# A change to a kernel

A Trainium2 kernel in Tile for eight cores. Each change is traced through the code before it is run; then its result is given, and at the end why.

## The inputs

From the reference program:

~~~python
kernel_name = 'mk_adaln_d1_jaxref_r4_8b40f5'
~~~

The reference program's inputs, by name, type and shape, before any split over the cores:

~~~text
L0_attn_x: bfloat16 [4, 1024, 256]
L0_attn_Wq: bfloat16 [256, 256]
L0_attn_bq: bfloat16 [256]
L0_attn_Wk: bfloat16 [256, 256]
L0_attn_bk: bfloat16 [256]
L0_attn_Wv: bfloat16 [256, 256]
L0_attn_bv: bfloat16 [256]
L0_ffn_gate_w: bfloat16 [256, 8]
L0_ffn_dense_1_w: bfloat16 [8, 1024, 256]
L0_ffn_dense_1_b: bfloat16 [8, 1024]
L0_ffn_dense_2_w: bfloat16 [8, 256, 512]
L0_ffn_dense_2_b: bfloat16 [8, 256]
L0_c: bfloat16 [4, 256]
L0_wmod: bfloat16 [256, 1536]
~~~

## The kernel

This version passes the check below. Lines that stand in the diff are not repeated here, as marked.

~~~python
import numpy as np
import ml_dtypes
from concourse import mybir
import concourse.bass as bass
from concourse.libnrt import ArmIdentity, PhysicalAddress, get_dma_mask_from_physical
BF = mybir.dt.bfloat16
F32 = mybir.dt.float32
F16 = mybir.dt.float16
U16 = mybir.dt.uint16
U32 = mybir.dt.uint32
I32 = mybir.dt.int32
A = mybir.ActivationFunctionType
OP = mybir.AluOpType
AX = mybir.AxisListType
C = 168
NS = 8 * C
GROUPS = [[0, 1, 2, 3, 4], [5, 6, 7]]
CORES = [list(range(8))]
def input_shard_spec():
    return {
        "L0_attn_x": (("core_a", "core_b"), "hbm", None),
        "L0_c": (("core_a", "core_b"), None),
        "L0_ffn_dense_1_w": ("core_a", ("core_b", "hbm"), None),
        "L0_ffn_dense_2_w": ("core_a", None, ("core_b", "hbm")),
    }
def _bf_consts():
    e = np.arange(256)
    f = np.arange(129)
    ang = 2 * np.pi * np.outer(e, f) / 256.0
    Fm = np.zeros((256, 260))
    Fm[:, 0:129] = np.cos(ang)
    Fm[:, 129] = np.cos(ang[:, 1])
    Fm[:, 130:259] = -np.sin(ang)
    Fm[:, 130] = 0.0
    Fm[:, 258] = 0.0
    Fm[:, 259] = -np.sin(ang[:, 1])
    d = np.arange(256)
    IA = 2 * np.cos(2 * np.pi * np.outer(np.arange(128), d) / 256.0)
    IA[0] = 1.0
    IB = -2 * np.sin(2 * np.pi * np.outer(np.arange(128), d) / 256.0)
    IB[0] = (-1.0) ** d
    IF = np.stack([IA, IB]) / 256.0
    p = np.arange(128)
    tri = (p[:, None] <= p[None, :]).astype(float)
    tris = (p[:, None] < p[None, :]).astype(float)
    io = np.tile(1.0 + np.repeat(np.arange(C), 8)[None, :], (128, 1))
    bf = ml_dtypes.bfloat16
    return (Fm.reshape(2, 128, 260).transpose(1, 0, 2).reshape(128, 520).astype(bf),
            np.concatenate([np.eye(128), tri, tris], axis=1).astype(bf),
            IF.transpose(1, 0, 2).reshape(128, 512).astype(bf), io.astype(bf))
def _h_consts():
    p = np.arange(128)
    b16 = (p[:, None] % 16 == p[None, :] % 16).astype(float)
    oj = (p[:, None] // 16 == np.arange(8)[None, :]).astype(float)
    return np.concatenate([b16, oj], axis=1).astype(np.float16)
def _f_consts():
    io8 = np.arange(8)
    ce = np.zeros((2, 8))
    inn = np.zeros((2, 8))
    zz = np.zeros((2, 8))
    for g, es in enumerate(GROUPS):
        for i, e in enumerate(es):
            ce[g, e] = i * C - len(es) * C
            inn[g, e] = 1.0
        zz[g] = len(es) * C
# ... lines 66 to 76 stand in the diff
    rank = arm.logical % 8
    dst = PhysicalAddress.from_phys(phys[0], node_id=arm.node_id_4)
    if rank == 0:
        return rank, dst, [bin(get_dma_mask_from_physical(phys[r], phys[0])).count("1") for r in range(1, 8)]
    return rank, dst, get_dma_mask_from_physical(phys[rank], phys[0])
def kernel(tc, ins, outs):
    nc = tc.nc
    x = ins["L0_attn_x"]
    with (
        tc.sbuf_pool(name="const", bufs=1) as cp,
        tc.sbuf_pool(name="work", bufs=2) as wp,
        tc.psum_pool(name="ps", bufs=1) as ps,
    ):
        def bank(shape, tag, dt=F32):
            n = int(np.prod(shape[1:]))
            t = ps.tile([128, 512 if dt == F32 else 1024], dt, name="bank%d" % tag, tag="bank%d" % tag)
            v = t[:shape[0], :n]
            if len(shape) == 3:
                v = v.rearrange("p (a b) -> p a b", a=shape[1])
            return v
        nc.scalar.preload_act_table_set("natural_log_exp_and_others")
        pid = nc.gpsimd.partition_id()
        c0, c1, c2, c3 = _bf_consts()
        xt = cp.tile([128, 4, 256], BF, name="xt")
        nc.sync.dma_start(out=xt[:], in_=x[0].rearrange("(t p) d -> p t d", p=128))
        cF = cp.tile([128, 520], BF, name="cF")
        nc.scalar.dma_start(out=cF[:], in_=nc.inline_tensor(c0, name="cFd")[:])
        wq = cp.tile([128, 3, 2, 256], BF, name="wq")
        rows = cp.tile([44, 256], BF, name="rows")
        for i, n in enumerate(["bq", "bk", "bv"]):
            nc.scalar.dma_start(out=rows[i:i + 1, :], in_=ins["L0_attn_" + n][None, :])
        nc.scalar.dma_start(out=rows[3:4, :], in_=ins["L0_c"][:, :])
        cb = cp.tile([128, 384], BF, name="cb")
        nc.sync.dma_start(out=cb[:], in_=nc.inline_tensor(c1, name="cbd")[:])
        for i, n in enumerate(["Wq", "Wk", "Wv"]):
            nc.sync.dma_start(out=wq[:, i], in_=ins["L0_attn_" + n][:, :].rearrange("(k p) d -> p k d", p=128))
        wm = cp.tile([128, 2, 1536], BF, name="wm")
        wmv = ins["L0_wmod"][:, :].rearrange("(k p) m -> p k m", p=128)
        nc.scalar.dma_start(out=wm[:, :, 0:512], in_=wmv[:, :, 0:512])
        nc.gpsimd.dma_start(out=rows[4:12, :], in_=ins["L0_ffn_dense_2_b"][:, :])
        nc.gpsimd.dma_start(out=rows[12:44, :], in_=ins["L0_ffn_dense_1_b"][:, :].rearrange("e (j c) -> (e j) c", c=256))
        w1 = cp.tile([128, 4, 2, 256], BF, name="w1")
        nc.scalar.dma_start(out=w1[:], in_=ins["L0_ffn_dense_1_w"][:, :, :].rearrange("e (f g) d -> f e g d", g=2))
        w2 = cp.tile([128, 4, 2, 128], BF, name="w2")
        nc.sync.dma_start(out=w2[:], in_=ins["L0_ffn_dense_2_w"][:, :, :].rearrange("e (t p) f -> p e t f", p=128))
        nc.sync.dma_start(out=wm[:, :, 512:1536], in_=wmv[:, :, 512:1536])
        IFt = cp.tile([128, 512], BF, name="IFt")
        nc.sync.dma_start(out=IFt[:], in_=nc.inline_tensor(c2, name="IFd")[:])
        iot = cp.tile([128, 8 * C], BF, name="iot")
        nc.sync.dma_start(out=iot[:], in_=nc.inline_tensor(c3, name="iotd")[:])
        gw = cp.tile([128, 2, 8], BF, name="gw")
        nc.gpsimd.dma_start(out=gw[:], in_=ins["L0_ffn_gate_w"][:, :].rearrange("(t p) e -> p t e", p=128))
        hc = cp.tile([128, 136], F16, name="hc")
# ... lines 130 to 138 stand in the diff
        tris = cb[:, 256:384]
        IFc = IFt[:].rearrange("p (k f) -> p k f", k=2)
        iota1 = iot[:].rearrange("p (c e) -> p c e", e=8)
        b16 = hc[:, 0:128]
        oj = hc[:, 128:136]
        io8 = fc[:, 0:8]
        ceg = fc[:, 8:24].rearrange("p (g e) -> p g e", g=2)
        ing = fc[:, 24:40].rearrange("p (g e) -> p g e", g=2)
# ... lines 147 to 152 stand in the diff
        nc.vector.memset(eps8[:], 1e-8)
        tiny = cp.tile([128, 1], F32, name="tiny")
        nc.vector.memset(tiny[:], 1e-19)
        st1 = cp.tile([128, 4, 6], F32, name="st1")
        mv1 = cp.tile([128, 4, 2], F32, name="mv1")
        for t in range(4):
            nc.vector.bn_stats(out=st1[:, t], in_=xt[:, t])
        for t in range(4):
            nc.vector.bn_aggr(out=mv1[:, t], in_=st1[:, t])
        def rstd_of(mv, n, nm):
            l = wp.tile([128, n], F32, name="lnv" + nm)
            r = cp.tile([128, n], F32, name="rstd" + nm)
            nc.scalar.activation(l[:], mv, A.Ln, bias=eps5[:])
            nc.scalar.activation(r[:], l[:], A.Exp, scale=-0.5)
            return r
        rp = bank([128, 24], 6, BF)
        for k in range(2):
            nc.tensor.transpose(rp[:, 12 * k:12 * k + 12], rows[0:12, 128 * k:128 * k + 128], ident[0:12, 0:12])
        rT = cp.tile([128, 2, 12], BF, name="rT")
        nc.vector.tensor_copy(out=rT[:], in_=rp.rearrange("p (k a) -> p k a", k=2))
        rp2 = bank([128, 2, 44], 7, BF)
        for g in range(2):
            nc.tensor.transpose(rp2[:, g], rows[0:44, g:256:2], ident[0:44, 0:44])
        b1c = cp.tile([128, 2, 32], F32, name="b1c")
        nc.vector.tensor_copy(out=b1c[:], in_=rp2[:, :, 12:44])
        b1v = cp.tile([128, 32], F32, name="b1v")
        nc.vector.tensor_scalar(out=b1v[:], in0=b1c[:, 1], scalar1=1.0, scalar2=None, op0=OP.add)
        sc = cp.tile([128, 2], BF, name="sc")
        scn = cp.tile([128, 2], F32, name="scn")
        sce = cp.tile([128, 2], F32, name="sce")
        nc.vector.tensor_scalar(out=scn[:], in0=rT[:, :, 3], scalar1=-1.0, scalar2=80.0, op0=OP.mult, op1=OP.min)
        nc.scalar.activation(sce[:], scn[:], A.Exp)
        nc.vector.tensor_scalar(out=sce[:], in0=sce[:], scalar1=1.0, scalar2=None, op0=OP.add)
        nc.vector.reciprocal(out=scn[:], in_=sce[:])
        nc.vector.tensor_tensor(out=sc[:], in0=scn[:], in1=rT[:, :, 3], op=OP.mult)
        rstd1 = rstd_of(mv1[:, :, 1], 4, "a")
        xn = cp.tile([128, 4, 256], BF, name="xn")
        for t in range(4):
            nc.vector.tensor_scalar(out=xn[:, t], in0=xt[:, t], scalar1=mv1[:, t, 0:1], scalar2=rstd1[:, t:t + 1],
                                    op0=OP.subtract, op1=OP.mult)
        Aw = cp.tile([128, 3, 2, 260], BF, name="Aw")
        for j in range(3):
            for dt in range(2):
                pa = bank([128, 260], (2 * j + dt) % 4)
                for k in range(2):
                    nc.tensor.matmul(pa, lhsT=wq[:, j, k, 128 * dt:128 * dt + 128], rhs=Fm[:, k], start=k == 0, stop=k == 1)
                if (j + dt) % 2:
                    nc.scalar.copy(Aw[:, j, dt], pa)
                else:
                    nc.vector.tensor_copy(out=Aw[:, j, dt], in_=pa)
        brow = cp.tile([1, 3, 260], BF, name="brow")
        for j in range(3):
            pb = bank([1, 260], 4 + j % 2)
            for k in range(2):
# ... lines 207 to 213 stand in the diff
                        nc.tensor.matmul(pmn[:, 2 * i + dt:2 * i + dt + 1],
                                         lhsT=wm[:, k, 256 * ch + 128 * dt:256 * ch + 128 * dt + 128],
                                         rhs=sc[:, k:k + 1], start=k == 0, stop=k == 1)
            m = cp.tile([128, len(chunks), 2], F32, name="mod" + nm)
            nc.vector.tensor_copy(out=m[:], in_=pmn.rearrange("p (a b) -> p a b", b=2))
            return m
        m1 = modcols([0, 1], "a")
        ca1 = cp.tile([128, 2], F32, name="ca1")
        nc.vector.tensor_scalar(out=ca1[:], in0=m1[:, 1], scalar1=1.0, scalar2=None, op0=OP.add)
        hT = cp.tile([128, 2, 512], BF, name="hT")
        pt = bank([128, 2, 512], 6, BF)
        for t in range(4):
            for dt in range(2):
# ... lines 227 to 238 stand in the diff
                if j == 2:
                    nc.vector.tensor_copy(out=z[:, j], in_=pz)
                else:
# ... lines 242 to 283 stand in the diff
                    nc.tensor.transpose(pw[:, o:o + 128], w1[:, i, g, 128 * dt:128 * dt + 128], ident)
            for t in range(2):
                nc.tensor.transpose(pw[:, 512 + 128 * t:640 + 128 * t], w2[:, i, t], ident)
            nc.vector.tensor_copy(out=wsend[:, i, 0:512], in_=pw[:, 0:512])
            nc.scalar.mul(wsend[:, i, 512:768], pw[:, 512:768], 1.0 / 1.702)
        for i in range(4):
            wtrans(i)
        def wgather(pieces):
            with tc.collective(replica_groups=CORES, shared_outs=[wr[:, i] for i in pieces], sems=len(pieces)) as cc:
                incs = [cc.remote_dma_broadcast_einops(wr[:, i], wsend[:, i], remote_sem=cc.sems[n], repeat="R p f -> S p R f")
                        for n, i in enumerate(pieces)]
# ... lines 295 to 322 stand in the diff
        mk = cp.tile([128, 4, 8], BF, name="mk")
        v8 = cp.tile([128, 4, 8], F32, name="v8")
# ... lines 325 to 394 stand in the diff
        ok = cp.tile([128, 4, 8], F32, name="ok")
        nc.gpsimd.tensor_scalar(out=ok[:], in0=pos[:], scalar1=float(C), scalar2=None, op0=OP.is_lt)
        s4 = [128, 4, 8]
        sl = cp.tile([128, 2, 2, 4], F32, name="sl")
        for g in range(2):
            va = cp.tile(s4, F32, name="va%d" % g)
            vb = cp.tile(s4, F32, name="vb%d" % g)
            nc.gpsimd.tensor_tensor(out=va[:], in0=pos[:], in1=ceg[:, g, None, :].broadcast_to(s4), op=OP.add)
            nc.gpsimd.tensor_tensor(out=vb[:], in0=ok[:], in1=ing[:, g, None, :].broadcast_to(s4), op=OP.mult)
            nc.gpsimd.tensor_tensor(out=va[:], in0=va[:], in1=vb[:], op=OP.mult)
            tm = cp.tile([128, 2, 4, 8], F32, name="tm%d" % g)
            for k in range(2):
                nc.gpsimd.tensor_tensor(out=tm[:, k], in0=va[:], in1=oh[:, k], op=OP.mult)
            nc.vector.tensor_reduce(out=sl[:, g], in_=tm[:], axis=AX.X, op=OP.add)
        slf = cp.tile([128, 2, 8], F32, name="slf")
        nc.gpsimd.tensor_tensor(out=slf[:], in0=sl[:].rearrange("p g k t -> p g (k t)"), in1=zg, op=OP.add)
# ... lines 411 to 421 stand in the diff
            nc.gpsimd.memset(y[:, len(es) * C:], 0.0)
            ys.append(y)
        b2g = cp.tile([128, 2, 8], F32, name="b2g")
        for k in range(2):
            nc.vector.tensor_scalar(out=b2g[:, k], in0=b2c[:, k], scalar1=gbc[:, k:k + 1], scalar2=None, op0=OP.mult)
        def disp(e0, e1):
            n = (e1 - e0) * C
            pd = [bank([128, n], 6 + q) for q in range(2)]
            for dt in range(2):
# ... lines 431 to 436 stand in the diff
        def up(e):
            i, a = e % 4, e // 4
            gsb = wp.tile([128, 4, C], BF, name="gsb", bufs=3)
            vsb = wp.tile([128, 4, C], BF, name="vsb", bufs=3)
            for jp in range(2):
                pg = bank([128, 2, C], 2 * jp)
                pv = bank([128, 2, C], 2 * jp + 1)
                for g, pb in ((0, pg), (1, pv)):
                    for jj in range(2):
                        j = 2 * jp + jj
                        for dt in range(2):
                            o = (dt * 2 + g) * 128
                            nc.tensor.matmul(pb[:, jj], lhsT=wr[:, i, 4 * a + j, o:o + 128], rhs=hg[:, dt, C * e:C * e + C], start=dt == 0, stop=dt == 1)
                for jj in range(2):
                    j = 2 * jp + jj
                    nc.scalar.activation(gsb[:, j], pg[:, jj], A.Identity, bias=b1c[:, 0, 4 * e + j:4 * e + j + 1])
                    nc.vector.tensor_scalar(out=vsb[:, j], in0=pv[:, jj], scalar1=b1v[:, 4 * e + j:4 * e + j + 1], scalar2=10.0,
                                            op0=OP.add, op1=OP.min)
            nc.vector.tensor_scalar(out=gsb[:], in0=gsb[:], scalar1=9.0, scalar2=None, op0=OP.min)
            ssb = wp.tile([128, 4, C], BF, name="ssb", bufs=3)
            nc.scalar.activation(ssb[:], gsb[:], A.Silu, scale=1.702)
            hh = wp.tile([128, 4, C], BF, name="hh", bufs=3)
            if e < 5:
                nc.vector.tensor_scalar(out=vsb[:], in0=vsb[:], scalar1=-8.0, scalar2=None, op0=OP.max)
                nc.gpsimd.tensor_tensor(out=hh[:], in0=vsb[:], in1=ssb[:], op=OP.mult)
            else:
                nc.vector.scalar_tensor_tensor(out=hh[:], in0=vsb[:], scalar=-8.0, in1=ssb[:], op0=OP.max, op1=OP.mult)
            hhs[e] = hh
        def down(e):
            i, a = e % 4, e // 4
            hh = hhs.pop(e)
            g = 0 if e in GROUPS[0] else 1
            o = GROUPS[g].index(e) * C
            py = bank([128, 2, C], 4 + e % 2)
            for dt in range(2):
                for j in range(4):
                    nc.tensor.matmul(py[:, dt], lhsT=wr[:, i, 4 * a + j, 512 + 128 * dt:640 + 128 * dt], rhs=hh[:, j], start=j == 0, stop=j == 3)
            nc.scalar.activation(ys[g][:, o:o + C, 0], py[:, 0], A.Identity, bias=b2g[:, 0, e:e + 1], scale=gbc[:, 0:1])
            nc.vector.tensor_scalar(out=ys[g][:, o:o + C, 1], in0=py[:, 1], scalar1=gbc[:, 1:2], scalar2=b2g[:, 1, e:e + 1], op0=OP.mult, op1=OP.add)
        gk = [[None, None], [None, None]]
        def gather(g):
            for k in range(2):
                gt = cp.tile([128, 512, 2], BF, name="gk%d%d" % (g, k))
# ... lines 480 to 497 stand in the diff
        for t in range(4):
            pk = bank([128, 2, 256], t)
            for k in range(2):
                for dt in range(2):
                    for g in range(2):
                        nc.tensor.matmul(pk[:, k, 128 * dt:128 * dt + 128], lhsT=gk[g][k][:, 128 * t:128 * t + 128, dt], rhs=ident,
                                         start=g == 0, stop=g == 1)
            nc.vector.scalar_tensor_tensor(out=x2[:, t], in0=pk[:, 0], scalar=wk[:, 0, t:t + 1], in1=x2[:, t], op0=OP.mult, op1=OP.add)
            nc.vector.scalar_tensor_tensor(out=ot[:, t], in0=pk[:, 1], scalar=wk[:, 1, t:t + 1], in1=x2[:, t], op0=OP.mult, op1=OP.add)
        og = cp.tile([128, 4, 8, 256], BF, name="og")
        ov = outs[0][:, :, :].rearrange("b (h t p) d -> p t (b h) d", p=128, t=4)
        with tc.collective(replica_groups=CORES, shared_outs=[og[:]], sems=4) as cc:
            for arm in tc.SwitchCoreId([mybir.EngineType.Pool, mybir.EngineType.SP], n=256):
                rank, dst, masks = _route(arm)
                if rank == 0:
                    cc.wait_entry_barrier(synchronizes=[og[:]])
                for t in range(4):
                    if rank == 0:
                        cc.wait_inc(cc.sems[t], sum(masks), acquire=[og[:, t]])
                        nc.sync.dma_start(out=ov[:, t, 0], in_=ot[:, t])
                        nc.sync.dma_start(out=ov[:, t, 1:8], in_=og[:, t, 1:8])
                    else:
                        cc.remote_dma(og[:, t, rank], ot[:, t], remote_sem=cc.sems[t], pid=dst.pnc, routing_id=dst.rid,
                                      dma_engine_mask=masks)
~~~

## The check

Each version is built for the chip and then run in the instruction-level simulator with its race detector on. The run must end, and the outputs must be finite and agree with the reference within bounds. A version can fail by a data race, a semaphore race, a deadlock, NaN or inf, wrong values, a read of memory that it has not written, or a refusal by the build. The simulator fills memory that was never written with NaN and refuses most reads of bytes that still belong to an earlier tile. Tile gives a tile its slot at its first write; tiles of one tag take their slots in the order in which the code first writes them, while other ready work may be reordered; a deadlock over slots is found when the kernel is built.

## Change 1, to the kernel above

~~~diff
--- before.py
+++ after.py
@@ -66,11 +66,14 @@
     row = np.concatenate([io8, ce.reshape(-1), inn.reshape(-1), zz.reshape(-1)])
     return np.tile(row[None, :], (128, 1)).astype(np.float32)
 def _pm_consts():
-    t = np.zeros((8, 8, 128))
-    for r in range(8):
-        if r % 2 == 1:
-            t[r, r - 1, :] = 1.0
-    return t.reshape(64, 128).astype(ml_dtypes.bfloat16)
+    t = np.zeros((8, 128, 8, 4))
+    first = np.arange(128) == 0
+    for r in range(1, 8, 2):
+        t[r, :, r - 1, 0] = 1.0
+        t[r, :, r - 1, 1] = 1.0
+        t[r, :, r - 1, 2] = first
+        t[r, :, r - 1, 3] = first - 1.0
+    return t.reshape(1024, 32).astype(np.float32)
 def _route(arm):
     base = int(arm) // 8 * 8
     phys = {ArmIdentity(base + j, n=256).logical % 8: (base + j) % 128 for j in range(8)}
@@ -130,9 +133,9 @@
         nc.gpsimd.dma_start(out=hc[:], in_=nc.inline_tensor(_h_consts(), name="hcd")[:])
         fc = cp.tile([128, 56], F32, name="fc")
         nc.gpsimd.dma_start(out=fc[:], in_=nc.inline_tensor(_f_consts(), name="fcd")[:])
-        pm = cp.tile([8, 128], BF, name="pm")
+        pm = cp.tile([128, 8, 4], F32, name="pm")
         pmd = nc.inline_tensor(_pm_consts(), name="pmd")
-        nc.gpsimd.dma_start(out=pm[:], in_=pmd[bass.ds(pid * 8, 8), :])
+        nc.gpsimd.dma_start(out=pm[:].rearrange("p r c -> p (r c)"), in_=pmd[bass.ds(pid * 128, 128), :])
         Fm = cF[:].rearrange("p (k f) -> p k f", k=2)
         ident = cb[:, 0:128]
         tri = cb[:, 128:256]
@@ -147,6 +150,13 @@
         zg = fc[:, 40:56].rearrange("p (g e) -> p g e", g=2)
         ones = cp.tile([128, 128], BF, name="ones")
         nc.vector.memset(ones[:], 1.0)
+        wide = cp.tile([128, 512], BF, name="wide")
+        nc.vector.memset(wide[:], 1.0)
+        def warm(n, dep=None):
+            pw = bank([128, 512], 7)
+            for _ in range(n):
+                nc.tensor.matmul(pw, lhsT=ones[:] if dep is None else dep, rhs=wide[:], start=True, stop=True)
+        warm(8)
         eps5 = cp.tile([128, 1], F32, name="eps5")
         nc.vector.memset(eps5[:], 1e-5)
         eps8 = cp.tile([128, 1], F32, name="eps8")
@@ -207,7 +217,7 @@
                 nc.tensor.matmul(pb, lhsT=rT[:, k, j:j + 1], rhs=Fm[:, k], start=k == 0, stop=k == 1)
             nc.scalar.copy(brow[:, j], pb)
         def modcols(chunks, nm):
-            pmn = bank([128, 2 * len(chunks)], 5)
+            pmn = bank([128, 2 * len(chunks)], 3)
             for i, ch in enumerate(chunks):
                 for dt in range(2):
                     for k in range(2):
@@ -227,12 +237,45 @@
                 nc.tensor.transpose(pt[:, dt, 128 * t:128 * t + 128], xn[:, t, 128 * dt:128 * dt + 128], ident)
         nc.vector.tensor_scalar(out=hT[:, 0], in0=pt[:, 0], scalar1=ca1[:, 0:1], scalar2=m1[:, 0, 0:1], op0=OP.mult, op1=OP.add)
         nc.scalar.activation(hT[:, 1], pt[:, 1], A.Identity, bias=m1[:, 0, 1:2], scale=ca1[:, 1:2])
+        m2c = modcols([3, 4, 5], "b")
+        cb1 = cp.tile([128, 2], F32, name="cb1")
+        nc.vector.tensor_scalar(out=cb1[:], in0=m2c[:, 1], scalar1=1.0, scalar2=None, op0=OP.add)
+        def gclamp(out, g, shape, nm):
+            s = cp.tile(shape, F32, name="gs" + nm)
+            a = cp.tile(shape, F32, name="ga" + nm)
+            nc.vector.tensor_scalar(out=s[:], in0=g, scalar1=0.0, scalar2=2.0, op0=OP.is_ge, op1=OP.mult)
+            nc.vector.scalar_tensor_tensor(out=a[:], in0=s[:], scalar=-1.0, in1=g, op0=OP.add, op1=OP.mult)
+            nc.vector.tensor_scalar(out=a[:], in0=a[:], scalar1=0.25, scalar2=None, op0=OP.max)
+            nc.vector.scalar_tensor_tensor(out=out, in0=s[:], scalar=-1.0, in1=a[:], op0=OP.add, op1=OP.mult)
+        gbc = cp.tile([128, 2], F32, name="gbc")
+        gclamp(gbc[:], m2c[:, 2], [128, 2], "b")
+        b2c = cp.tile([128, 2, 8], F32, name="b2c")
+        nc.vector.tensor_copy(out=b2c[:], in_=rT[:, :, 4:12])
+        pga = bank([128, 256], 2)
+        for k in range(2):
+            nc.tensor.matmul(pga, lhsT=sc[:, k:k + 1].broadcast_to([128, 128]), rhs=wm[:, k, 512:768], start=k == 0, stop=k == 1)
+        gar = cp.tile([128, 256], F32, name="gar")
+        gclamp(gar[:], pga, [128, 256], "a")
+        IFg = cp.tile([128, 2, 256], BF, name="IFg")
+        for k in range(2):
+            nc.vector.tensor_tensor(out=IFg[:, k], in0=IFc[:, k], in1=gar[:], op=OP.mult)
+        gwp = cp.tile([128, 2, 8], BF, name="gwp")
+        sbc = cp.tile([128, 2], BF, name="sbc")
+        nc.vector.tensor_copy(out=sbc[:], in_=m2c[:, 0])
+        pg0 = bank([1, 8], 3)
+        for k in range(2):
+            nc.vector.tensor_scalar(out=gwp[:, k], in0=gw[:, k], scalar1=cb1[:, k:k + 1], scalar2=None, op0=OP.mult)
+            nc.tensor.matmul(pg0, lhsT=sbc[:, k:k + 1], rhs=gw[:, k], start=k == 0, stop=k == 1)
+        g0 = cp.tile([1, 2, 8], BF, name="g0")
+        nc.vector.tensor_copy(out=g0[:, 0], in_=pg0)
+        nc.vector.tensor_tensor(out=g0[:, 1], in0=pg0, in1=g0[:, 0], op=OP.subtract)
         qh = cp.tile([128, 4, 2, 130], BF, name="qh")
+        YQs, pos_ = [], []
         X = cp.tile([128, 4, 2, 130], BF, name="X")
         for t in range(4):
-            z = wp.tile([128, 3, 260], BF, name="z", bufs=4)
+            z = wp.tile([128, 3, 260], BF, name="z", bufs=3)
             for j in range(3):
-                pz = bank([128, 260], (3 * t + j) % 4)
+                pz = bank([128, 260], (3 * t + j) % 2)
                 for dt in range(2):
                     nc.tensor.matmul(pz, lhsT=hT[:, dt, 128 * t:128 * t + 128], rhs=Aw[:, j, dt], start=dt == 0, stop=False)
                 nc.tensor.matmul(pz, lhsT=ones[0:1, :], rhs=brow[0:1, j], start=False, stop=True)
@@ -242,42 +285,69 @@
                     nc.scalar.copy(z[:, j], pz)
             sq = wp.tile([128, 3, 260], BF, name="sq")
             nc.vector.tensor_tensor(out=sq[:], in0=z[:], in1=z[:], op=OP.mult)
-            m2 = wp.tile([128, 3, 130], BF, name="m2", bufs=4)
+            m2 = wp.tile([128, 3, 130], BF, name="m2", bufs=2)
             nc.vector.tensor_tensor(out=m2[:], in0=sq[:, :, 0:130], in1=sq[:, :, 130:260], op=OP.add)
-            lm = wp.tile([128, 3, 130], F32, name="lm", bufs=4)
+            lm = wp.tile([128, 3, 130], F32, name="lm", bufs=3)
             nc.scalar.activation(lm[:], m2[:], A.Ln, bias=tiny[:])
             nc.scalar.activation(lm[:], lm[:], A.Exp, scale=0.5)
             nc.scalar.activation(lm[:], lm[:], A.Ln, bias=eps8[:])
             nc.vector.tensor_tensor(out=lm[:, 1], in0=lm[:, 1], in1=lm[:, 2], op=OP.add)
-            r = wp.tile([128, 2, 130], BF, name="r", bufs=4)
+            r = wp.tile([128, 2, 130], BF, name="r", bufs=2)
             nc.scalar.activation(r[:], lm[:, 0:2], A.Exp, scale=-1.0)
             zz = z[:].rearrange("p j (h f) -> p j h f", h=2)
             nc.gpsimd.tensor_tensor(out=qh[:, t], in0=zz[:, 0], in1=r[:, 0:1].broadcast_to([128, 2, 130]), op=OP.mult)
-            kn = wp.tile([128, 2, 130], BF, name="kn", bufs=4)
+            nc.gpsimd.tensor_copy(out=qh[:, t, 1, 0:1], in_=qh[:, t, 0, 128:129])
+            kn = wp.tile([128, 2, 130], BF, name="kn", bufs=2)
             nc.vector.tensor_tensor(out=kn[:], in0=zz[:, 1], in1=r[:, 1:2].broadcast_to([128, 2, 130]), op=OP.mult)
-            t1 = wp.tile([128, 2, 130], BF, name="t1", bufs=4)
-            t2 = wp.tile([128, 2, 130], BF, name="t2", bufs=4)
+            t1 = wp.tile([128, 2, 130], BF, name="t1", bufs=2)
+            t2 = wp.tile([128, 2, 130], BF, name="t2", bufs=2)
             nc.vector.tensor_tensor(out=t1[:], in0=kn[:], in1=zz[:, 2, 0:1].broadcast_to([128, 2, 130]), op=OP.mult)
             nc.vector.tensor_tensor(out=t2[:], in0=kn[:], in1=zz[:, 2, 1:2].broadcast_to([128, 2, 130]), op=OP.mult)
             nc.vector.tensor_tensor(out=X[:, t, 0], in0=t1[:, 0], in1=t2[:, 1], op=OP.subtract)
             nc.vector.tensor_tensor(out=X[:, t, 1], in0=t1[:, 1], in1=t2[:, 0], op=OP.add)
+            S = bank([128, 260], 2)
+            nc.tensor.matmul(S, lhsT=tri, rhs=X[:, t].rearrange("p h f -> p (h f)"), start=True, stop=t == 0)
+            for tt in range(t):
+                nc.tensor.matmul(S, lhsT=ones[:], rhs=X[:, tt].rearrange("p h f -> p (h f)"), start=False, stop=tt == t - 1)
+            sb = wp.tile([128, 2, 130], BF, name="sb", bufs=2)
+            nc.scalar.copy(sb[:], S.rearrange("p (h f) -> p h f", h=2))
+            t3 = wp.tile([128, 2, 130], BF, name="t3", bufs=2)
+            t4 = wp.tile([128, 2, 130], BF, name="t4", bufs=2)
+            nc.vector.tensor_tensor(out=t3[:], in0=sb[:], in1=qh[:, t, 0:1].broadcast_to([128, 2, 130]), op=OP.mult)
+            nc.vector.tensor_tensor(out=t4[:], in0=sb[:], in1=qh[:, t, 1:2].broadcast_to([128, 2, 130]), op=OP.mult)
+            Y = wp.tile([128, 256], BF, name="Y", bufs=4)
+            nc.vector.tensor_tensor(out=Y[:, 0:129], in0=t3[:, 0, 0:129], in1=t4[:, 1, 0:129], op=OP.add)
+            nc.vector.tensor_tensor(out=Y[:, 129:256], in0=t3[:, 1, 1:128], in1=t4[:, 0, 1:128], op=OP.subtract)
+            pyq = bank([128, 4, 128], 3, BF)
+            for k in range(2):
+                nc.tensor.transpose(pyq[:, 2 + k], qh[:, t, k, 0:128], ident)
+            for k in range(2):
+                nc.tensor.transpose(pyq[:, k], Y[:, 128 * k:128 * k + 128], ident)
+            YQ = wp.tile([128, 4, 128], BF, name="YQ", bufs=4)
+            nc.vector.tensor_copy(out=YQ[:], in_=pyq)
+            YQs.append(YQ)
+            po = bank([128, 256], 4 + t)
+            nc.tensor.matmul(po, lhsT=ident, rhs=xt[:, t], start=True, stop=False)
+            for k in range(2):
+                nc.tensor.matmul(po, lhsT=YQ[:, k], rhs=IFg[:, k], start=False, stop=False)
+            pos_.append(po)
         Xf = X[:].rearrange("p t h f -> p t (h f)")
-        pe = bank([1, 260], 4)
-        for t in range(4):
-            nc.tensor.matmul(pe, lhsT=ones[:, 0:1], rhs=Xf[:, t], start=t == 0, stop=t == 3)
-        ex = cp.tile([1, 2, 260], BF, name="ex")
-        nc.vector.tensor_copy(out=ex[:, 0], in_=pe)
-        nc.vector.tensor_tensor(out=ex[:, 1], in0=pe, in1=ex[:, 0], op=OP.subtract)
-        exr = cp.tile([8, 520], BF, name="exr")
+        pe = bank([128, 4], 3)
+        for t in range(4):
+            for n, l in enumerate([X[:, t, 0, 0:128], X[:, t, 1, 0:128], X[:, t, 0, 128:129].broadcast_to([128, 128])]):
+                nc.tensor.matmul(pe[:, n:n + 1], lhsT=l, rhs=ones[:, 0:1], start=t == 0 and n == 0, stop=t == 3 and n == 2)
+        ex = cp.tile([128, 4], F32, name="ex")
+        nc.vector.tensor_copy(out=ex[:, 0:3], in_=pe[:, 0:3])
+        nc.vector.tensor_copy(out=ex[:, 3:4], in_=pe[:, 0:1])
+        exr = cp.tile([128, 8, 4], F32, name="exr")
         with tc.collective(replica_groups=CORES, shared_outs=[exr[:]], sems=1) as cc:
             (recv,) = cc.sems
-            inc = cc.remote_dma_broadcast_einops(exr[:], ex[:].rearrange("p a f -> p (a f)"), remote_sem=recv,
-                                                 repeat="R p f -> S (R p) f")
+            inc = cc.remote_dma_broadcast_einops(exr[:], ex[:], remote_sem=recv, repeat="R p f -> S p R f")
             cc.wait_inc(recv, inc, acquire=[exr[:]])
         wsend = cp.tile([128, 4, 768], BF, name="wsend")
         wr = cp.tile([128, 4, 8, 768], BF, name="wr")
         def wtrans(i):
-            pw = bank([128, 768], 6 + i % 2, BF)
+            pw = bank([128, 768], i % 2, BF)
             for dt in range(2):
                 for g in range(2):
                     o = (dt * 2 + g) * 128
@@ -295,28 +365,17 @@
                 for n, i in enumerate(pieces):
                     cc.wait_inc(cc.sems[n], incs[n], acquire=[wr[:, i]])
         wgather([0, 1, 2, 3])
-        m2c = modcols([3, 4, 5], "b")
-        cb1 = cp.tile([128, 2], F32, name="cb1")
-        nc.vector.tensor_scalar(out=cb1[:], in0=m2c[:, 1], scalar1=1.0, scalar2=None, op0=OP.add)
-        def gclamp(out, g, shape, nm):
-            s = cp.tile(shape, F32, name="gs" + nm)
-            a = cp.tile(shape, F32, name="ga" + nm)
-            nc.vector.tensor_scalar(out=s[:], in0=g, scalar1=0.0, scalar2=2.0, op0=OP.is_ge, op1=OP.mult)
-            nc.vector.scalar_tensor_tensor(out=a[:], in0=s[:], scalar=-1.0, in1=g, op0=OP.add, op1=OP.mult)
-            nc.vector.tensor_scalar(out=a[:], in0=a[:], scalar1=0.25, scalar2=None, op0=OP.max)
-            nc.vector.scalar_tensor_tensor(out=out, in0=s[:], scalar=-1.0, in1=a[:], op0=OP.add, op1=OP.mult)
-        gbc = cp.tile([128, 2], F32, name="gbc")
-        gclamp(gbc[:], m2c[:, 2], [128, 2], "b")
-        b2c = cp.tile([128, 2, 8], F32, name="b2c")
-        nc.vector.tensor_copy(out=b2c[:], in_=rT[:, :, 4:12])
-        pga = bank([128, 256], 5)
+        pr = cp.tile([128, 8, 4], F32, name="pr")
+        nc.vector.tensor_tensor(out=pr[:], in0=exr[:], in1=pm[:], op=OP.mult)
+        P = cp.tile([128, 4], F32, name="P")
+        nc.vector.tensor_reduce(out=P[:], in_=pr[:].rearrange("p r c -> p c r"), axis=AX.X, op=OP.add)
+        nc.vector.tensor_tensor(out=P[:, 2:3], in0=P[:, 2:3], in1=P[:, 3:4], op=OP.add)
+        G = cp.tile([128, 2, 256], BF, name="G")
+        Gt = cp.tile([128, 2, 256], F32, name="Gt")
         for k in range(2):
-            nc.tensor.matmul(pga, lhsT=sc[:, k:k + 1].broadcast_to([128, 128]), rhs=wm[:, k, 512:768], start=k == 0, stop=k == 1)
-        gar = cp.tile([128, 256], F32, name="gar")
-        gclamp(gar[:], pga, [128, 256], "a")
-        IFg = cp.tile([128, 2, 256], BF, name="IFg")
-        for k in range(2):
-            nc.vector.tensor_tensor(out=IFg[:, k], in0=IFc[:, k], in1=gar[:], op=OP.mult)
+            nc.scalar.activation(Gt[:, k], IFg[:, 1], A.Identity, scale=P[:, 1 + k:2 + k])
+            nc.vector.scalar_tensor_tensor(out=G[:, k], in0=IFg[:, 0], scalar=P[:, k:k + 1], in1=Gt[:, k], op0=OP.mult, op1=OP.add)
+        hg = cp.tile([128, 2, NS], BF, name="hg")
         x2 = cp.tile([128, 4, 256], F32, name="x2")
         xn2 = cp.tile([128, 4, 256], BF, name="xn2")
         oh = cp.tile([128, 2, 4, 8], F32, name="oh")
@@ -325,70 +384,49 @@
         i8 = cp.tile([128, 4, 8], U32, name="i8")
         pos = cp.tile([128, 4, 8], F32, name="pos")
         D = cp.tile([128, 4, C, 8], BF, name="D")
-        for t in range(4):
-            S = bank([128, 260], t % 2)
-            nc.tensor.matmul(S, lhsT=tri, rhs=Xf[:, t], start=True, stop=False)
-            for tt in range(t):
-                nc.tensor.matmul(S, lhsT=ones[:], rhs=Xf[:, tt], start=False, stop=False)
-            nc.tensor.matmul(S, lhsT=pm[:], rhs=exr[:, 0:260], start=False, stop=False)
-            nc.tensor.matmul(S, lhsT=pm[:], rhs=exr[:, 260:520], start=False, stop=True)
-            sb = wp.tile([128, 2, 130], BF, name="sb", bufs=4)
-            nc.scalar.copy(sb[:], S.rearrange("p (h f) -> p h f", h=2))
-            t1 = wp.tile([128, 2, 130], BF, name="t1", bufs=4)
-            t2 = wp.tile([128, 2, 130], BF, name="t2", bufs=4)
-            nc.vector.tensor_tensor(out=t1[:], in0=sb[:], in1=qh[:, t, 0:1].broadcast_to([128, 2, 130]), op=OP.mult)
-            nc.vector.tensor_tensor(out=t2[:], in0=sb[:], in1=qh[:, t, 1:2].broadcast_to([128, 2, 130]), op=OP.mult)
-            Y = wp.tile([128, 2, 130], BF, name="Y", bufs=4)
-            nc.vector.tensor_tensor(out=Y[:, 0], in0=t1[:, 0], in1=t2[:, 1], op=OP.add)
-            nc.vector.tensor_tensor(out=Y[:, 1], in0=t1[:, 1], in1=t2[:, 0], op=OP.subtract)
-            nc.vector.tensor_copy(out=Y[:, 1, 0:1], in_=Y[:, 0, 128:129])
-            py = bank([128, 2, 128], 4, BF)
-            for k in range(2):
-                nc.tensor.transpose(py[:, k], Y[:, k, 0:128], ident)
-            YT = wp.tile([128, 2, 128], BF, name="YT", bufs=4)
-            nc.scalar.copy(YT[:], py)
-            po = bank([128, 256], 2 + t % 2)
-            nc.tensor.matmul(po, lhsT=ident, rhs=xt[:, t], start=True, stop=False)
-            for k in range(2):
-                nc.tensor.matmul(po, lhsT=YT[:, k], rhs=IFg[:, k], start=False, stop=k == 1)
+        pd0 = bank([128, 2, C], 0)
+        for t in range(4):
+            po = pos_[t]
+            for k in range(2):
+                nc.tensor.matmul(po, lhsT=YQs[t][:, 2 + k], rhs=G[:, k], start=False, stop=k == 1)
             st2 = wp.tile([128, 6], F32, name="st2", bufs=4)
             nc.vector.bn_stats(out=st2[:], in_=po)
             mv2 = wp.tile([128, 2], F32, name="mv2", bufs=4)
             nc.vector.bn_aggr(out=mv2[:], in_=st2[:])
-            nc.scalar.copy(x2[:, t], po)
             r2 = rstd_of(mv2[:, 1:2], 1, "b%d" % t)
             nc.vector.tensor_scalar(out=xn2[:, t], in0=po, scalar1=mv2[:, 0:1], scalar2=r2[:], op0=OP.subtract, op1=OP.mult)
-            ph = bank([128, 2, 128], 5, BF)
+            ph = bank([128, 2, 128], 3, BF)
             for k in range(2):
                 nc.tensor.transpose(ph[:, k], xn2[:, t, 128 * k:128 * k + 128], ident)
-            h2T = wp.tile([128, 2, 128], BF, name="h2T", bufs=4)
-            nc.vector.tensor_scalar(out=h2T[:, 0], in0=ph[:, 0], scalar1=cb1[:, 0:1], scalar2=m2c[:, 0, 0:1], op0=OP.mult, op1=OP.add)
-            nc.scalar.activation(h2T[:, 1], ph[:, 1], A.Identity, bias=m2c[:, 0, 1:2], scale=cb1[:, 1:2])
-            pg = bank([128, 8], 6)
-            for k in range(2):
-                nc.tensor.matmul(pg, lhsT=h2T[:, k], rhs=gw[:, k], start=k == 0, stop=k == 1)
-            gts = wp.tile([128, 8], F32, name="gts", bufs=4)
-            nc.vector.tensor_copy(out=gts[:], in_=pg)
-            nc.vector.max_with_indices(out_max=v8[:, t], out_indices=i8[:, t], in_=gts[:])
-            idf = wp.tile([128, 2], F32, name="idf", bufs=4)
-            nc.vector.tensor_copy(out=idf[:], in_=i8[:, t, 0:2])
-            for k in range(2):
-                nc.vector.tensor_scalar(out=oh[:, k, t], in0=io8, scalar1=idf[:, k:k + 1], scalar2=None, op0=OP.is_equal)
+            xT = wp.tile([128, 2, 128], BF, name="xT", bufs=4)
+            nc.scalar.copy(xT[:], ph)
+            nc.scalar.copy(x2[:, t], po)
+            pg = bank([128, 8], 2)
+            for k in range(2):
+                nc.tensor.matmul(pg, lhsT=xT[:, k], rhs=gwp[:, k], start=k == 0, stop=False)
+            for k in range(2):
+                nc.tensor.matmul(pg, lhsT=ones[0:1, :], rhs=g0[:, k], start=False, stop=k == 1)
+            nc.vector.max_with_indices(out_max=v8[:, t], out_indices=i8[:, t], in_=pg)
+            nc.vector.tensor_tensor(out=oh[:, :, t], in0=io8[:, None, :].broadcast_to([128, 2, 8]),
+                                    in1=i8[:, t, 0:2, None].broadcast_to([128, 2, 8]), op=OP.is_equal)
             nc.vector.tensor_tensor(out=mk[:, t], in0=oh[:, 0, t], in1=oh[:, 1, t], op=OP.add)
-            pp = bank([128, 8], 7)
+            pp = bank([128, 8], 1)
             nc.tensor.matmul(pp, lhsT=tris, rhs=mk[:, t], start=True, stop=t == 0)
             for tt in range(t):
                 nc.tensor.matmul(pp, lhsT=ones[:], rhs=mk[:, tt], start=False, stop=tt == t - 1)
             pq = wp.tile([128, 8], BF, name="pq", bufs=4)
             nc.vector.scalar_tensor_tensor(out=pq[:], in0=pp, scalar=1.0, in1=mk[:, t], op0=OP.add, op1=OP.mult)
             nc.scalar.copy(pos[:, t], pp)
-            nc.vector.tensor_tensor(out=D[:, t], in0=iota1,
-                                    in1=pq[:, None, :].broadcast_to([128, C, 8]), op=OP.is_equal)
+            nc.vector.tensor_tensor(out=D[:, t], in0=iota1, in1=pq[:, None, :].broadcast_to([128, C, 8]), op=OP.is_equal)
+            for dt in range(2):
+                nc.tensor.matmul(pd0[:, dt], lhsT=xn2[:, t, 128 * dt:128 * dt + 128], rhs=D[:, t, :, 0], start=t == 0 and dt == 0, stop=t == 3 and dt == 1)
         wk = cp.tile([128, 2, 4], F32, name="wk")
         dv = cp.tile([128, 4], F32, name="dv")
         nc.vector.tensor_tensor(out=dv[:], in0=v8[:, :, 1], in1=v8[:, :, 0], op=OP.subtract)
         ed = cp.tile([128, 4], F32, name="ed")
         nc.scalar.activation(ed[:], dv[:], A.Exp)
+        dum = cp.tile([128, 1], F32, name="dum")
+        nc.scalar.activation(dum[:], ed[:, 0:1], A.Silu)
         nc.vector.tensor_scalar(out=dv[:], in0=ed[:], scalar1=1.0, scalar2=None, op0=OP.add)
         nc.vector.reciprocal(out=wk[:, 0], in_=dv[:])
         nc.vector.tensor_tensor(out=wk[:, 1], in0=wk[:, 0], in1=ed[:], op=OP.mult)
@@ -411,11 +449,10 @@
         W = cp.tile([128, 16, 8], F16, name="W")
         nc.gpsimd.tensor_tensor(out=W[:], in0=oj[:, None, :].broadcast_to([128, 16, 8]),
                                 in1=slf[:].rearrange("p g a -> p (g a)")[:, :, None].broadcast_to([128, 16, 8]), op=OP.mult)
-        pc = bank([128, 128], 4)
+        pc = bank([128, 128], 5)
         nc.tensor.matmul(pc, lhsT=b16, rhs=W[:].rearrange("p a b -> p (a b)"), start=True, stop=True)
         idC = cp.tile([128, 2, 2, 32], U16, name="idC")
         nc.vector.tensor_scalar(out=idC[:], in0=pc.rearrange("p (g k a) -> p g k a", g=2, k=2), scalar1=2.0, scalar2=None, op0=OP.mult)
-        hg = cp.tile([128, 2, NS], BF, name="hg")
         ys = []
         for g, es in enumerate(GROUPS):
             y = cp.tile([128, len(es) * C + 8, 2], BF, name="y%d" % g)
@@ -431,6 +468,8 @@
                 for t in range(4):
                     nc.tensor.matmul(pd[dt], lhsT=xn2[:, t, 128 * dt:128 * dt + 128], rhs=D[:, t, :, e0:e1].transpose([0, 2, 1]),
                                      start=t == 0, stop=t == 3)
+            emit(e0, e1, pd)
+        def emit(e0, e1, pd):
             nc.vector.tensor_scalar(out=hg[:, 0, C * e0:C * e1], in0=pd[0], scalar1=cb1[:, 0:1], scalar2=m2c[:, 0, 0:1], op0=OP.mult, op1=OP.add)
             nc.scalar.activation(hg[:, 1, C * e0:C * e1], pd[1], A.Identity, bias=m2c[:, 0, 1:2], scale=cb1[:, 1:2])
         hhs = {}
@@ -480,18 +519,20 @@
                 nc.gpsimd.indirect_copy(gt[:], ys[g][:], idC[:, g, k], i_know_this_is_slow=True)
                 gk[g][k] = gt
         with tc.manual_schedule(engines={mybir.EngineType.PE}):
-            disp(0, 1)
+            emit(0, 1, [pd0[:, 0], pd0[:, 1]])
+            disp(1, 4)
             up(0)
-            disp(1, 4)
-            for e in range(1, 8):
-                up(e)
+            up(1)
+            for e in range(2, 8):
                 if e == 2:
                     disp(4, 7)
                 if e == 5:
                     disp(7, 8)
-                down(e - 1)
-                if e - 1 == GROUPS[0][-1]:
+                up(e)
+                down(e - 2)
+                if e - 2 == GROUPS[0][-1]:
                     gather(0)
+            down(6)
             down(7)
             gather(1)
         ot = cp.tile([128, 4, 256], BF, name="ot")
~~~

### Trace

1. Hunks in order.
 - `_pm_consts`: now 1024x32 fp32. `pm` is [128,8,4] F32, loaded from rows `pid*128`.
 - `wide` and `warm(8)`: bank 7.
 - `modcols`: bank 5 to bank 3.
 - `modcols("b")`, `gclamp`, `pga` (bank 2) and `IFg` move ahead of the z loop. `gwp`, `sbc`, `pg0` (bank 3) and `g0` are new.
 - z loop: `pz` in banks 0/1, smaller `bufs`, `S` in bank 2, `pyq` in bank 3, `po` in banks 4+t left open. One element of `qh` is overwritten.
 - `pe` becomes [128,4] in bank 3; `ex` and `exr` go F32 over 128 partitions. `wtrans` uses banks 0/1.
 - `pr`, `P`, `Gt`, `G` are new. The second loop uses `ph` bank 3, `pg` bank 2, `pp` bank 1, `pd0` bank 0.
 - `dum` is added, `pc` goes to bank 5, `emit` is split out, and `down` lags `up` by two.

2. `pm` load. For pid 7 the slice is rows 896..1023 of 1024. Row (r,p) holds 8x4 values, matching `"p r c -> p (r c)"` = 32 columns. Only odd r has nonzeros, at sender r-1, as in the removed table. In bounds.

3. `warm(8)`. `ones` and `wide` are memset first. The output is 512 fp32, one full bank, and every matmul has start=True. Nothing reads it. The next bank 7 tile is `rp2`, also written by TensorE, and TensorE writes land in issue order by the Trainium skill's PSUM page. `rp2` is read before po of t=3 takes the bank.

4. Moved names. `sc` and `rT` precede `modcols("a")`; `gw`, `wm` and `IFt` are loaded at the top; `gbc`, `b2c`, `cb1`, `m2c` keep their names and gain earlier writers. `pg0` is read by two DVE instructions, each with a single PSUM input. Bank 3 holds, in order, pa, pmn a, pmn b, pg0, four pyq, pe, four ph; each is consumed before the next is written, so the order contains no cycle.

5. z loop slots, with bufs `z` 3, `lm` 3, `m2`, `r`, `kn`, `t1..t4`, `sb` 2. Is any held past its iteration? All readers sit in the same trip. Of the `wp` tiles only `YQ` is kept, in `YQs`: four tiles, `bufs=4`, for t=0..3. A fifth is never requested.

6. Prefix. At t=0 `S` takes `tri` with start and stop. At t=3 it takes `tri` plus three `ones` matmuls, the last with `stop=tt == t - 1`. The two old matmuls with `pm` have left, so the sum is local and the peer's part must come from `G`.

7. Packing of Y. `Y[:, 0:129]` takes real bins 0..128 and `Y[:, 129:256]` takes imaginary bins 1..127: 129+127=256, all written. The second transpose, columns 128..255, therefore has row 0 = real bin 128 and rows 1..127 imaginary, which is what `IB[0] = (-1.0) ** d` expects.

8. `qh[:, t, 1, 0:1]` is replaced by real bin 128. Does it spoil Y? `t4[:, 1, 0]` becomes S_im[0]·q_re[128]. Column 130 of `Fm` is zero, so imaginary bin 0 of k and v is exactly zero, X_im[0]=0, and the term vanishes. `t4[:, 0, 0]` is skipped by `1:128`. The copy reads what the preceding Pool instruction wrote in the same partition, hence by the same core, and Tile tracks the dependency. Harmless.

9. Peer contribution. The inverse of P·conj(q) is q_re(P_re·IA + P_im·IB) + q_im(P_im·IA − P_re·IB). `G[:, 0]` = IFg0·P[0]+IFg1·P[1] is the first bracket. `G[:, 1]` = IFg0·P[1]+IFg1·P[2] needs P[2] = −P_re for bins 1..127. `pm` columns 2 and 3 are `first` and `first - 1.0`, and ex[3] copies pe[0], so after the in-place add P[2] = −P_re there, and P_re[128] at bin 0. At bin 0 the q row is q_re[128], P[1]=0 and IFg1 is the alternating row: the Nyquist term, exactly once. The algebra agrees.

10. `pe` flags. Only t=0, n=0 has start; it clears the whole bank's bits in all four quadrants. The n=1 and n=2 columns find clear bits and overwrite; t=1..3 add. Could a later column issue before the start? X half 0 is written before half 1, and the matmuls are coded in that order; all inputs become ready in program order. Column 3 of `pe` is never written, and the reads are `pe[:, 0:3]` and `pe[:, 0:1]`. `ex` column 3 is filled by the second copy. No unwritten read.

11. Exchange. `ex` [128,4] goes to `exr` [128,8,4] with "R p f -> S p R f", the pattern by which `wsend[:, i]` [128,768] goes to `wr[:, i]` [128,8,768]. `cc.wait_inc(recv, inc, acquire=[exr[:]])` precedes the multiply by `pm`. All 32 values per partition are written and finite, so a zero mask gives zero.

12. Open groups in banks 4..7. po starts with `ident` and stays open until `YQs[t][:, 2 + k]` times `G`, stop at k=1. Which tiles touch banks 4..7 in between? `pe` is in 3, `wtrans` in 0/1, `S` in 2, `pmn` in 3. `pb`, `rp`, `pt`, `rp2` come earlier; `pc`, `disp`, `down` come later. No start reaches those bits.

13. Second loop operands. `max_with_indices` reads `pg` [128,8] from PSUM, one tensor. `oh[:, :, t]` is [128,2,8]; `io8` and the U32 indices both broadcast to it and sit in SBUF, and VectorE computes in fp32, so indices 0..7 compare exactly. `pg` sums xn2·(gw·cb1) plus shift·gw held as a high and a low bf16 part: the old logits, with comparable rounding.

14. `pd0` in bank 0. At t=0, dt=0 start clears the bank; dt=1 overwrites on clear bits; t=1..3 accumulate; stop at t=3, dt=1. Both dt matmuls need the same `xn2[:, t]` and `D[:, t]`, so dt=0 leads. 2·168=336 fp32 fits. `pp`, `pg` and `ph` are in banks 1, 2, 3. The last bank 0 user before it, `wtrans(2)`, is copied out first, and `emit` reads pd0 before `up(0)` writes bank 0.

15. Expert pipeline. Order: emit 0, disp(1,4), up 0, up 1; then e=2: disp(4,7), up 2, down 0; e=5: disp(7,8), up 5, down 3; e=7: up 7, down 5; then down 6, down 7. Does `hh` with bufs=3 suffice? At up(3) the live tiles are hh1 and hh2, hh0 having been freed by down(0) ahead of it on PE. At up(7), hh5 and hh6 are live. `gather(0)` comes after down(4), so group 0 is complete. `hg` columns 1..3 are emitted before up(1), and column 7 before up(7). Banks 6/7 held po of t=2,3, already drained by `xn2` and `x2`.

16. Space. New tiles are small: `YQ` 2 KiB over its slots counted at 1 KiB each is 4 KiB in all, `Gt` 2 KiB, `G` and `wide` 1 KiB each, `t3`/`t4` about 2 KiB. Lower `bufs` gives back about as much. `dum` is written and never read, and costs 4 bytes.

17. Weighing. Order, flags and algebra all close. The riskiest new accesses are the shared-bank groups with a single start (`pe`, `pd0`), closed by `start=t == 0 and n == 0` and `start=t == 0 and dt == 0` issued first, together with the long-open po groups that no later start touches. Remaining doubt lies in builder checks on the thin broadcast and in rounding near routing ties. The forecast is that the version passes.

Verdict before the run: it passes the check (chance of passing: 82 in 100).

### Result

The version passed the check.

## Why change 1 passed

A near version was refused by the build:

~~~text
ValueError: Not enough space for pool "work" with 57.75 kb per partition, max_allocated=0 in MemoryType.SB. There was 52.09375 kb per partition left
Pool allocated at kernel.py:106
~~~

From that version to this one:

~~~diff
--- before.py
+++ after.py
@@ -274,5 +274,5 @@
         X = cp.tile([128, 4, 2, 130], BF, name="X")
         for t in range(4):
-            z = wp.tile([128, 3, 260], BF, name="z", bufs=4)
+            z = wp.tile([128, 3, 260], BF, name="z", bufs=3)
             for j in range(3):
                 pz = bank([128, 260], (3 * t + j) % 2)
@@ -286,20 +286,20 @@
             sq = wp.tile([128, 3, 260], BF, name="sq")
             nc.vector.tensor_tensor(out=sq[:], in0=z[:], in1=z[:], op=OP.mult)
-            m2 = wp.tile([128, 3, 130], BF, name="m2", bufs=4)
+            m2 = wp.tile([128, 3, 130], BF, name="m2", bufs=2)
             nc.vector.tensor_tensor(out=m2[:], in0=sq[:, :, 0:130], in1=sq[:, :, 130:260], op=OP.add)
-            lm = wp.tile([128, 3, 130], F32, name="lm", bufs=4)
+            lm = wp.tile([128, 3, 130], F32, name="lm", bufs=3)
             nc.scalar.activation(lm[:], m2[:], A.Ln, bias=tiny[:])
             nc.scalar.activation(lm[:], lm[:], A.Exp, scale=0.5)
             nc.scalar.activation(lm[:], lm[:], A.Ln, bias=eps8[:])
             nc.vector.tensor_tensor(out=lm[:, 1], in0=lm[:, 1], in1=lm[:, 2], op=OP.add)
-            r = wp.tile([128, 2, 130], BF, name="r", bufs=4)
+            r = wp.tile([128, 2, 130], BF, name="r", bufs=2)
             nc.scalar.activation(r[:], lm[:, 0:2], A.Exp, scale=-1.0)
             zz = z[:].rearrange("p j (h f) -> p j h f", h=2)
             nc.gpsimd.tensor_tensor(out=qh[:, t], in0=zz[:, 0], in1=r[:, 0:1].broadcast_to([128, 2, 130]), op=OP.mult)
             nc.gpsimd.tensor_copy(out=qh[:, t, 1, 0:1], in_=qh[:, t, 0, 128:129])
-            kn = wp.tile([128, 2, 130], BF, name="kn", bufs=4)
+            kn = wp.tile([128, 2, 130], BF, name="kn", bufs=2)
             nc.vector.tensor_tensor(out=kn[:], in0=zz[:, 1], in1=r[:, 1:2].broadcast_to([128, 2, 130]), op=OP.mult)
-            t1 = wp.tile([128, 2, 130], BF, name="t1", bufs=4)
-            t2 = wp.tile([128, 2, 130], BF, name="t2", bufs=4)
+            t1 = wp.tile([128, 2, 130], BF, name="t1", bufs=2)
+            t2 = wp.tile([128, 2, 130], BF, name="t2", bufs=2)
             nc.vector.tensor_tensor(out=t1[:], in0=kn[:], in1=zz[:, 2, 0:1].broadcast_to([128, 2, 130]), op=OP.mult)
             nc.vector.tensor_tensor(out=t2[:], in0=kn[:], in1=zz[:, 2, 1:2].broadcast_to([128, 2, 130]), op=OP.mult)
@@ -310,8 +310,8 @@
             for tt in range(t):
                 nc.tensor.matmul(S, lhsT=ones[:], rhs=X[:, tt].rearrange("p h f -> p (h f)"), start=False, stop=tt == t - 1)
-            sb = wp.tile([128, 2, 130], BF, name="sb", bufs=4)
+            sb = wp.tile([128, 2, 130], BF, name="sb", bufs=2)
             nc.scalar.copy(sb[:], S.rearrange("p (h f) -> p h f", h=2))
-            t3 = wp.tile([128, 2, 130], BF, name="t3", bufs=4)
-            t4 = wp.tile([128, 2, 130], BF, name="t4", bufs=4)
+            t3 = wp.tile([128, 2, 130], BF, name="t3", bufs=2)
+            t4 = wp.tile([128, 2, 130], BF, name="t4", bufs=2)
             nc.vector.tensor_tensor(out=t3[:], in0=sb[:], in1=qh[:, t, 0:1].broadcast_to([128, 2, 130]), op=OP.mult)
             nc.vector.tensor_tensor(out=t4[:], in0=sb[:], in1=qh[:, t, 1:2].broadcast_to([128, 2, 130]), op=OP.mult)
@@ -336,5 +336,5 @@
         for t in range(4):
             for n, l in enumerate([X[:, t, 0, 0:128], X[:, t, 1, 0:128], X[:, t, 0, 128:129].broadcast_to([128, 128])]):
-                nc.tensor.matmul(pe[:, n:n + 1], lhsT=l, rhs=ones[:, 0:1], start=t == 0, stop=t == 3)
+                nc.tensor.matmul(pe[:, n:n + 1], lhsT=l, rhs=ones[:, 0:1], start=t == 0 and n == 0, stop=t == 3 and n == 2)
         ex = cp.tile([128, 4], F32, name="ex")
         nc.vector.tensor_copy(out=ex[:, 0:3], in_=pe[:, 0:3])
@@ -420,5 +420,5 @@
             nc.vector.tensor_tensor(out=D[:, t], in0=iota1, in1=pq[:, None, :].broadcast_to([128, C, 8]), op=OP.is_equal)
             for dt in range(2):
-                nc.tensor.matmul(pd0[:, dt], lhsT=xn2[:, t, 128 * dt:128 * dt + 128], rhs=D[:, t, :, 0], start=t == 0, stop=t == 3)
+                nc.tensor.matmul(pd0[:, dt], lhsT=xn2[:, t, 128 * dt:128 * dt + 128], rhs=D[:, t, :, 0], start=t == 0 and dt == 0, stop=t == 3 and dt == 1)
         wk = cp.tile([128, 2, 4], F32, name="wk")
         dv = cp.tile([128, 4], F32, name="dv")
~~~

The place most likely to break was SBUF space. The near version asked 57.75 kb for pool "work" with 52.09375 kb left, 5.65625 kb too much.

Three groups of lines cut `bufs`. With each slot rounded up to 32 bytes per partition, `z` and `lm` (4 to 3) return 1568 bytes each, and `m2` (4 to 2) returns 1600. `r`, `kn`, `t1`, `t2`, `sb`, `t3` and `t4` (4 to 2) return 1088 each. That is 12352 bytes, 12.0625 KiB, so about 45.69 kb is now asked. The rule is the message's: a pool must fit in what is left. Fewer slots are safe because every reader of these tiles sits in the same trip; of the `wp` tiles only `YQ` outlives it, with `bufs=4` for four trips.

The flags changed too. With `start=t == 0` on every column of `pe` and both halves of `pd0`, each later start would clear the bank's written-bits. The t=1 matmuls would then overwrite the earlier columns' t=0 share. By the Trainium skill's PSUM page that gives wrong sums without an error. `start=t == 0 and n == 0` and `start=t == 0 and dt == 0` prevent it. The build refused the near version first, so this fault was not run.

On a chip. No chip run of this version is shown, and a pass in the simulator leaves that open.

The trace in hindsight. Steps 10 and 14 found the single starts; step 5 showed the smaller `bufs` suffice. Space was left unsummed.

Step 16: "`YQ` 2 KiB" is false: a slot is 4·128·2 = 1024 bytes, 4 KiB in four. "Gives back about as much" recounts right: 10176 bytes against about 10 KiB listed. Counting the removed tiles as well, the change shrinks SBUF by about 4 KiB, which the step did not show. `dum` "costs 4 bytes" is false too: its slot is rounded up to 32 bytes per partition.

Step 4: the list for bank 3 is incomplete. `pv` of each `up` (at jp=1) and `pk` at t=3 take the bank after `ph`; the order still holds no cycle.

Step 10: "all inputs become ready in program order" is false: n=2 reads X half 0, written before the half 1 that n=1 reads. It is harmless, since bank 3 frees for `pe` only after the last `pyq` is copied.

The pass settles step 17's doubts on the broadcast operand and routing ties, for these inputs.

To carry over. When a change adds multi-slot work tiles to a nearly full SBUF, add up slots times padded bytes against what it removes. Where several column groups accumulate interleaved in one PSUM bank and quadrant, check that no matmul after the first one issued there carries start.
